# A change to a kernel

A Trainium2 kernel in Tile. Each change is traced through the code before it is run; then its result is given, and at the end why.

## The inputs

The reference program's inputs, by name, type and shape:

~~~text
x: float32 [8, 256, 32, 32]
L0_conv_g1: float32 [256]
L0_conv_b1: float32 [256]
L0_conv_wq: float32 [256, 256]
L0_conv_bq: float32 [256]
L0_conv_wk: float32 [256, 256]
L0_conv_bk: float32 [256]
L0_conv_wv: float32 [1024, 256]
L0_conv_bv: float32 [1024]
L0_conv_wp: float32 [256, 1024]
L0_conv_bp: float32 [256]
L0_conv_g2: float32 [256]
L0_conv_b2: float32 [256]
L0_conv_w1: float32 [1024, 256]
L0_conv_bb1: float32 [1024]
L0_conv_w2: float32 [256, 1024]
L0_conv_bb2: float32 [256]
L1_conv_w1: float32 [64, 256]
L1_conv_bn1_g: float32 [64]
L1_conv_bn1_b: float32 [64]
L1_conv_bn1_m: float32 [64]
L1_conv_bn1_v: float32 [64]
L1_conv_woff: float32 [27, 64, 3, 3]
L1_conv_boff: float32 [27]
L1_conv_w2: float32 [64, 64, 3, 3]
L1_conv_dcn_b: float32 [64]
L1_conv_bn2_g: float32 [64]
L1_conv_bn2_b: float32 [64]
L1_conv_bn2_m: float32 [64]
L1_conv_bn2_v: float32 [64]
L1_conv_w3: float32 [256, 64]
L1_conv_bn3_g: float32 [256]
L1_conv_bn3_b: float32 [256]
L1_conv_bn3_m: float32 [256]
L1_conv_bn3_v: float32 [256]
L2_conv_weights: float32 [256, 256, 3, 3]
L2_conv_gamma: float32 [256]
L2_conv_beta: float32 [256]
L3_conv_w_cv1: float32 [128, 256, 3, 3]
L3_conv_bn1_g: float32 [128]
L3_conv_bn1_b: float32 [128]
L3_conv_bn1_m: float32 [128]
L3_conv_bn1_v: float32 [128]
L3_conv_w_dw: float32 [128, 1, 3, 3]
L3_conv_b_dw: float32 [128]
L3_conv_ln_g: float32 [128]
L3_conv_ln_b: float32 [128]
L3_conv_w_inp: float32 [128, 128]
L3_conv_b_inp: float32 [128]
L3_conv_w_off: float32 [128, 72]
L3_conv_b_off: float32 [72]
L3_conv_w_msk: float32 [128, 36]
L3_conv_b_msk: float32 [36]
L3_conv_w_out: float32 [128, 256]
L3_conv_b_out: float32 [256]
L3_conv_bn2_g: float32 [256]
L3_conv_bn2_b: float32 [256]
L3_conv_bn2_m: float32 [256]
L3_conv_bn2_v: float32 [256]
~~~

## The kernel

This version passes the check below. Parts that the changes do not touch are left out, as marked.

~~~python
from contextlib import ExitStack
import concourse.bass as bass
import concourse.tile as tile
from concourse import mybir
from concourse.masks import make_identity
from concourse._compat import with_exitstack
F32 = mybir.dt.float32
BF16 = mybir.dt.bfloat16
I32 = mybir.dt.int32
I16 = mybir.dt.int16
AF = mybir.ActivationFunctionType
ALU = mybir.AluOpType
AX = mybir.AxisListType
PSUM = bass.MemoryType.PSUM
DRAM = bass.MemoryType.DRAM
P = 128
C = 256
H = W = 32
N = H * W
HALF = N // 2
NT = N // P
# ... lines 22 to 25 left out
PF = 1152
# ... lines 27 to 29 left out
CB = 64
K2 = 9
G3, GC = 4, 32
GK = G3 * K2
VW = W + 2
VF = (H + 4) * VW + 4
SB = 10
SR = SB * 3 * G3
QP = N // 4
# ... lines 39 to 48 left out
BN_L1A, BN_L1B, BN_L1C, BN_L3A, BN_L3B = 0, 1, 2, 4, 5
def interior(flat, rows=H, row0=0):
    o = (row0 + 1) * PW
    return flat[:, o : o + rows * PW].rearrange("c (r w) -> c r w", w=PW)[:, :, 1 : W + 1]
def tap(flat, t, rows, row0):
    o = (row0 + t // 3) * PW + t % 3
    return flat[:, o : o + rows * PW].rearrange("c (r w) -> c r w", w=PW)[:, :, 0:W]
def window(flat, sx, sy, rows=H, row0=0):
    o = (row0 + sy) * VW + sx
    return flat[:, o : o + rows * VW].rearrange("c (r w) -> c r w", w=VW)[:, :, 0:W]
def pixels(ap):
    return ap.rearrange("c (r w) -> c r w", w=W)
@with_exitstack
def conv_seq_kernel(ctx: ExitStack, tc: tile.TileContext, d: dict, out: bass.AP):
    nc = tc.nc
    x_in = d["x"]
    B = x_in.shape[0]
    const = ctx.enter_context(tc.tile_pool(name="const", bufs=1))
    dram = ctx.enter_context(tc.tile_pool(name="dram", bufs=1, space=DRAM))
# ... lines 68 to 70 left out
    ident = const.tile([P, P], F32, name="ident")
# ... lines 72 to 76 left out
    def col(name, i=0, n=1, p=P):
        o = COL[name] + i
        return vec[:p, o : o + n]
    bn_s = const.tile([P, 7], F32, name="bn_s")
# ... lines 81 to 89 left out
    shift_out = const.tile([P, 2], F32, name="shift_out")
# ... lines 91 to 104 left out
        nc.scalar.activation(s, var, AF.Sqrt, bias=eps)
# ... lines 106 to 112 left out
    with ExitStack() as s0:
# ... lines 114 to 166 left out
        def project_qk(b, g, i):
# ... lines 168 to 170 left out
            wt, scale, bias = ((wq, 4.0, bq4), (wk, 1.0, bk1))[which]
            cols = slice(h * HALF, (h + 1) * HALF)
# ... lines 173 to 201 left out
        def enter_max(m):
            b, g, h = m
            q, _ = qks[b, g]
# ... lines 205 to 219 left out
        avs, sums = {}, {}
# ... lines 221 to 247 left out
        def invert(m, i):
            cols = slice(i * P, (i + 1) * P)
            nc.vector.reciprocal(rows[m][:, cols], rows[m][:, cols])
        def scale(m, pair):
# ... lines 252 to 258 left out
        def add_projected(b, g, t, h):
# ... lines 260 to 265 left out
            xs = x[:, t, b, h * HALF : (h + 1) * HALF]
# ... lines 267 to 280 left out
        for n, m in enumerate(blocks):
            b, g, h = m
            t0 = n * NT
            i = groups.index((b, g)) + 1
            nxt = groups[i] if i < len(groups) else None
# ... lines 286 to 318 left out
        with tc.manual_schedule(engines={mybir.EngineType.PE, mybir.EngineType.Activation, mybir.EngineType.DVE, mybir.EngineType.Pool}):
# ... lines 320 to 328 left out
    acc_d = dram.tile([B, P, 2, N], I16, name="acc_d")
    scaling = const.tile([P, 2], F32, name="scaling")
    with ExitStack() as s1_:
# ... lines 332 to 359 left out
        ws = w.tile([P, 2, 9, C], BF16, name="ws")
        xbs = [w.tile([P, 2, PF], BF16, name=f"xb{i}") for i in range(2)]
        for t in xbs:
            nc.gpsimd.memset(t, 0.0)
        sb = s1_.enter_context(tc.tile_pool(name="b_sb", bufs=2))
        hp = s1_.enter_context(tc.tile_pool(name="b_h", bufs=12))
        one = s1_.enter_context(tc.tile_pool(name="b_one", bufs=1))
        gp = s1_.enter_context(tc.tile_pool(name="b_g", bufs=3))
        pm = s1_.enter_context(tc.tile_pool(name="b_pm", bufs=2, space=PSUM))
        po = s1_.enter_context(tc.tile_pool(name="b_po", bufs=1, space=PSUM))
        pl = s1_.enter_context(tc.tile_pool(name="b_pl", bufs=3, space=PSUM))
        px = s1_.enter_context(tc.tile_pool(name="b_px", bufs=1, space=PSUM))
        pc = s1_.enter_context(tc.tile_pool(name="b_pc", bufs=1, space=PSUM))
        def bank():
            return pl.tile([P, 512], F32, name="pl")
        def fold_norm():
            s2, t2 = batch_norm(1, col("g2", 0, 2), col("b2", 0, 2))
# ... lines 377 to 383 left out
            nc.vector.tensor_add(bb1, ps[:, 0:8], col("bb1", 0, 8))
# ... lines 385 to 387 left out
        def signs(t):
            wf = gp.tile([P, 9, C], F32, name="g")
            nc.sync.dma_start(wf, d["l2_w"][t * P : (t + 1) * P])
            nc.scalar.activation(ws[:, t], wf, AF.Sign)
            nc.scalar.activation(wf, wf, AF.Abs)
            size = w.tile([P, C], F32, name=f"size{t}")
            nc.vector.tensor_reduce(size, wf.rearrange("p k o -> p o k"), AX.X, ALU.add)
# ... lines 395 to 402 left out
        def hidden(b, h, ht):
# ... lines 404 to 407 left out
            nc.scalar.activation(hh, ps, AF.Relu, bias=bb1[:, ht : ht + 1])
            nc.vector.tensor_scalar_min(hh, hh, 6.0)
            hids[b, h, ht] = hh
        def mlp_out(b, h, t):
# ... lines 412 to 414 left out
            xs = x[:, t, b, h * HALF : (h + 1) * HALF]
            nc.vector.scalar_tensor_tensor(xs, ps, col("bb2", t), xs, ALU.add, ALU.add)
        def corners(pool, wpool, pos, mask, npts, order):
            shape = [P, NT, npts, 2]
            nc.vector.tensor_scalar(pos, pos, -1.0, float(H), ALU.max, ALU.min)
# ... lines 420 to 426 left out
            nc.vector.tensor_scalar_min(low, low, float(H - 1))
# ... lines 428 to 430 left out
            nc.vector.tensor_scalar(lo, hi, -1.0, 1.0, ALU.mult, ALU.add)
            iy, ix = order
            cell = pool.tile([P, NT, npts], F32, name="cell")
            nc.vector.scalar_tensor_tensor(cell, low[:, :, :, iy], float(PW), low[:, :, :, ix], ALU.mult, ALU.add)
            wts = wpool.tile([P, NT, npts, 4], F32, name="wts")
            wm = pool.tile([P, NT, npts], F32, name="wm")
            for dy, wy in ((0, lo), (1, hi)):
                nc.vector.tensor_mul(wm, wy[:, :, :, iy], mask)
# ... lines 439 to 448 left out
        def reduced(b):
# ... lines 450 to 453 left out
            for h in range(2):
                r = slice(h * CB, (h + 1) * CB)
                nc.scalar.activation(
                    interior(h1, H // 2, h * H // 2), pixels(ps[r, :]), AF.Relu, bias=twice[r, 1:2], scale=twice[r, 0:1],
                )
        def table(b):
            v = one.tile([P, NCH, CB], F32, name="v1")
            for c0, c1_ in ((0, 8), (8, NCH)):
                ps = bank()
                for ch in range(c0, c1_):
                    nc.tensor.transpose(ps[:, (ch - c0) * CB : (ch - c0 + 1) * CB], h1[:, ch * P : (ch + 1) * P], ident[:CB, :CB])
                nc.scalar.copy(v[:, c0:c1_, :].rearrange("p a c -> p (a c)"), ps[:, : (c1_ - c0) * CB])
# ... lines 466 to 468 left out
        def offsets(b):
            offc = one.tile([CB, HALF], F32, name="offc")
            ps = bank()
            for k in range(9):
                for h in range(2):
                    nc.tensor.matmul(
                        ps[32 * h : 32 * h + 32, :], woff[:, k, :], tap(h1, k, H // 2, h * H // 2), start=k == 0, stop=k == 8,
                    )
            nc.scalar.activation(offc, ps[:CB, :], AF.Identity, bias=boff)
            offs[b] = offc
        def places(b):
            offc = offs.pop(b)
            ps = bank()
            for t in range(4):
                nc.tensor.transpose(ps[:, t * CB : (t + 1) * CB], offc[:, t * P : (t + 1) * P], ident[:CB, :CB])
            mask = one.tile([P, NT, K2], F32, name="mask")
            pos = one.tile([P, NT, K2, 2], F32, name="pos")
            for h in range(2):
                off = ps[:, : 4 * CB].rearrange("p (t o) -> p t o", o=CB)[:, :, 32 * h : 32 * h + 27]
                ts = slice(4 * h, 4 * h + 4)
                nc.scalar.activation(mask[:, ts, :], off[:, :, 18:27], AF.Sigmoid)
                nc.vector.tensor_add(pos[:, ts], off[:, :, 0:18].rearrange("p t (k i) -> p t k i", i=2), grid[:, ts])
            cell, wtss[b] = corners(one, sb, pos, mask, K2, (0, 1))
            idxs[b] = sb.tile([P, NT, K2], I32, name="idx")
            nc.vector.tensor_scalar_add(idxs[b], cell, float(PW + 1))
        def gather(b, t):
            g = gp.tile([P, K2, 4 * CB], F32, name="g")
            for k in range(K2):
# ... lines 497 to 502 left out
        def sample(b, t):
            g = gs.pop((b, t))
            gv = g.rearrange("p k (q c) -> p (k q) c", c=CB)
            wt = wtss[b][:, t].rearrange("p k q -> p (k q)").unsqueeze(2).to_broadcast([P, K2 * 4, CB])
            nc.vector.tensor_mul(gv, gv, wt)
            nc.vector.tensor_add(g[:, :, 0 : 2 * CB], g[:, :, 0 : 2 * CB], g[:, :, 2 * CB :])
            s = sb.tile([P, K2, CB], F32, name="samp")
            nc.vector.tensor_add(s, g[:, :, 0:CB], g[:, :, CB : 2 * CB])
            samps[b, t] = s
        def turn(b, t):
            sf = samps.pop((b, t)).rearrange("p k c -> p (k c)")
            if t == 0:
                sts[b] = one.tile([P, 5, N], F32, name="st")
            st = sts[b]
            ps = bank()
            for i in range(4):
                nc.tensor.transpose(ps[:, i * P : (i + 1) * P], sf[:, i * P : (i + 1) * P], ident)
            if t % 4 == 0:
                xcs[b] = px.tile([P, HALF], F32, name="px")
            nc.tensor.transpose(xcs[b][:CB, (t % 4) * P : (t % 4 + 1) * P], sf[:, 512:576], ident)
            nc.scalar.copy(st[:, 0:4, t * P : (t + 1) * P], ps.rearrange("p (i n) -> p i n", n=P))
            if t % 4 == 3:
                nc.scalar.copy(st[:CB, 4, (t // 4) * HALF : (t // 4 + 1) * HALF], xcs.pop(b)[:CB, :])
        h2s = {}
        def contract(b):
            st = sts.pop(b)
# ... lines 529 to 535 left out
            h2s[b] = one.tile([P, HALF], F32, name="h2")
            nc.scalar.activation(h2s[b], ps, AF.Relu, bias=twice[:, 3:4], scale=twice[:, 2:3])
        def expand(b, t):
            h2 = h2s[b]
            pss = [bank() for _ in range(2)]
            for h in range(2):
                r = slice(h * CB, (h + 1) * CB)
                nc.tensor.matmul(pss[h], c3[r, t * P : (t + 1) * P], h2[r, :], start=True, stop=True)
            i = BN_L1C + t
            for h in range(2):
                xs = x[:, t, b, h * HALF : (h + 1) * HALF]
                nc.vector.scalar_tensor_tensor(xs, pss[h], bn_s[:, i : i + 1], xs, ALU.mult, ALU.add)
            xs = x[:, t, b, :]
            nc.scalar.activation(xs, xs, AF.Relu, bias=bn_t[:, i : i + 1])
        def sign(b):
            for t in range(2):
                nc.scalar.activation(interior(xbs[b % 2][:, t, :]), pixels(x[:, t, b, :]), AF.Sign)
        def convolve(b, o, h):
            ps = pc.tile([P, HALF], F32, name="pc")
            n = 0
            for t in range(2):
                for k in range(9):
                    nc.tensor.matmul(
                        ps, ws[:, t, k, o * P : (o + 1) * P], tap(xbs[b % 2][:, t, :], k, H // 2, h * H // 2),
                        start=n == 0, stop=n == 17,
                    )
                    n += 1
            nc.vector.bn_stats(stats[:, 2, o, 2 * b + h, :], ps)
            ac = sb.tile([P, HALF], I16, name="ac", bufs=3)
            nc.scalar.copy(ac, ps)
            nc.sync.dma_start(acc_d[b, :, o, h * HALF : (h + 1) * HALF], ac)
        PERIOD = 85.0
        pieces = []
        def at(time, f, *args):
            pieces.append((time, len(pieces), lambda: f(*args)))
        for b in range(B):
            t0 = b * PERIOD
            for i in range(8):
                at(t0 + 3.5 * i, hidden, b, 0, i)
                at(t0 + 28 + 3.5 * i, hidden, b, 1, i)
            for t in range(2):
                at(t0 + 34 + 7 * t, mlp_out, b, 0, t)
                at(t0 + 60 + 4 * t, mlp_out, b, 1, t)
            at(t0 + 69, reduced, b)
            at(t0 + 72, offsets, b)
            at(t0 + 74, table, b)
            at(t0 + 77, places, b)
            for t in range(NT):
                at(t0 + 80 + 0.01 * t, gather, b, t)
                at(t0 + 98 + 9.9 * t, sample, b, t)
                at(t0 + 104 + 9.9 * t, turn, b, t)
            at(t0 + 178, contract, b)
            for t in range(2):
                at(t0 + 182 + 4 * t, expand, b, t)
            tc0 = ((3.6, 5.6, 6.6)[b] if b < 3 else 8) * PERIOD + (4 + 18 * (b - 3) if b > 2 else 0)
            if b == B - 1:
                tc0 = t0 + 190
            at(tc0 - 2, sign, b)
            for i, (o, h) in enumerate(((0, 0), (0, 1), (1, 0), (1, 1))):
                at(tc0 + (10 if b < 3 else 4.5) * i, convolve, b, o, h)
        with tc.manual_schedule(engines={mybir.EngineType.PE, mybir.EngineType.Activation, mybir.EngineType.DVE, mybir.EngineType.Pool}):
            bb1 = fold_norm()
            sizes = [signs(t) for t in range(2)]
            at(50.0, scale_signs, sizes)
            for _, _, f in sorted(pieces, key=lambda p: p[:2]):
                f()
        s3, t3 = batch_norm(2, col("gamma", 0, 2), col("beta", 0, 2), pre=scaling)
    with ExitStack() as s3_:
        w = s3_.enter_context(tc.tile_pool(name="d_w", bufs=1))
        wc = w.tile([P, 2, 9, P], F32, name="wc")
        nc.sync.dma_start(wc, d["l3_wcv1"].rearrange("(t p) k o -> p t k o", p=P))
        winp = w.tile([P, P], F32, name="winp")
        nc.sync.dma_start(winp, d["l3_winp"])
        wout = w.tile([P, C], F32, name="wout")
        nc.sync.dma_start(wout, d["l3_wout"])
        binp = w.tile([P, 1], F32, name="binp")
        nc.sync.dma_start(binp, d["l3_binp"].unsqueeze(1))
        wom0 = w.tile([P, 3 * GK], F32, name="wom0")
        nc.sync.dma_start(wom0, d["l3_wom"])
        bom0 = w.tile([P, 3 * GK], F32, name="bom0")
        nc.sync.dma_start(bom0, d["l3_bom"].partition_broadcast(P))
        wom = w.tile([P, 3 * GK], F32, name="wom")
        bom = w.tile([P, 3 * GK], F32, name="bom")
        for src, dst in ((wom0, wom), (bom0, bom)):
            for i in range(2):
                nc.vector.tensor_copy(
                    dst[:, i * GK : (i + 1) * GK].rearrange("p (k g) -> p g k", g=G3),
                    src[:, i : 2 * GK : 2].rearrange("p (g k) -> p g k", k=K2),
                )
            nc.vector.tensor_copy(
                dst[:, 2 * GK :].rearrange("p (k g) -> p g k", g=G3), src[:, 2 * GK :].rearrange("p (g k) -> p g k", k=K2),
            )
        center = w.tile([P, P], F32, name="center")
        nc.vector.tensor_scalar_add(center, ident, -1.0 / P)
        mean_w = w.tile([P, 32], F32, name="mean_w")
        nc.vector.memset(mean_w, 1.0 / P)
        ones3 = w.tile([P, P], F32, name="ones3")
# ... lines 633 to 649 stand in the diff
            return pp.tile([P, 512], F32, name="ps")
        group = w.tile([P, G3], F32, name="group")
# ... lines 652 to 810 stand in the diff
        nc.tensor.transpose(ps[:1, :P], most, ident)
        far = const.tile([1, 1], F32, name="far")
        nc.vector.tensor_reduce(far, ps[:1, :P], AX.X, ALU.max)
        nc.vector.tensor_scalar(far, far, 1.0, None, ALU.is_gt)
        flag = const.tile([1, 1], I32, name="flag")
        nc.vector.tensor_copy(flag, far)
    with tc.If(nc.values_load(flag[0:1, 0:1]) > 0):
        with ExitStack() as s3_:
            w = s3_.enter_context(tc.tile_pool(name="d_w", bufs=1))
            wc = w.tile([P, 2, 9, P], F32, name="wc")
            nc.sync.dma_start(wc, d["l3_wcv1"].rearrange("(t p) k o -> p t k o", p=P))
            winp = w.tile([P, P], F32, name="winp")
            nc.sync.dma_start(winp, d["l3_winp"])
            wom = w.tile([P, 3 * GK], F32, name="wom")
            nc.sync.dma_start(wom, d["l3_wom"])
            wout = w.tile([P, C], F32, name="wout")
            nc.sync.dma_start(wout, d["l3_wout"])
            binp = w.tile([1, P], F32, name="binp")
            nc.sync.dma_start(binp, d["l3_binp"].unsqueeze(0))
            inside = w.tile([1, PF], F32, name="inside")
            nc.sync.dma_start(inside, d["inside"].unsqueeze(0))
            bom = w.tile([P, 3 * GK], F32, name="bom")
            nc.sync.dma_start(bom, d["l3_bom"].partition_broadcast(P))
            grid = w.tile([P, NT, GK, 2], F32, name="grid3")
            nc.sync.dma_start(grid, d["grid3"])
            first = w.tile([P, GK], F32, name="first")
            nc.sync.dma_start(first, d["first"].partition_broadcast(P))
            mean_w = w.tile([P, P], F32, name="mean_w")
            nc.vector.memset(mean_w, 1.0 / P)
            xpad = w.tile([P, 2, PF], F32, name="xpad")
            nc.gpsimd.memset(xpad, 0.0)
            h3s = [w.tile([P, PF], F32, name=f"h3_{i}") for i in range(2)]
            for t in h3s:
                nc.gpsimd.memset(t, 0.0)
            sb = s3_.enter_context(tc.tile_pool(name="d_sb", bufs=2))
            one = s3_.enter_context(tc.tile_pool(name="d_one", bufs=1))
            gp = s3_.enter_context(tc.tile_pool(name="d_g", bufs=6))
            pp = s3_.enter_context(tc.tile_pool(name="d_ps", bufs=8, space=PSUM))
            def bank3():
                return pp.tile([P, 512], F32, name="ps")
            def l3_front(b):
                for t in range(2):
                    nc.scalar.copy(interior(xpad[:, t, :]), pixels(x[:, t, b, :]))
                h3 = h3s[b % 2]
                for h in range(2):
                    ps = bank3()
                    n = 0
                    for t in range(2):
                        for k in range(9):
                            nc.tensor.matmul(
                                ps, wc[:, t, k, :], tap(xpad[:, t, :], k, H // 2, h * H // 2), start=n == 0, stop=n == 17,
                            )
                            n += 1
                    nc.scalar.activation(
                        interior(h3, H // 2, h * H // 2), pixels(ps), AF.Silu,
                        bias=bn_t[:, BN_L3A : BN_L3A + 1], scale=bn_s[:, BN_L3A : BN_L3A + 1],
                    )
                v = sb.tile([P, NCH, P], F32, name="v3")
                for c0 in range(0, NCH, 4):
                    c1_ = min(c0 + 4, NCH)
                    ps = bank3()
                    for ch in range(c0, c1_):
                        dst = ps[:, (ch - c0) * P : (ch - c0 + 1) * P]
                        nc.tensor.matmul(dst, h3[:, ch * P : (ch + 1) * P], winp, start=True, stop=False)
                        nc.tensor.matmul(dst, inside[:, ch * P : (ch + 1) * P], binp, start=False, stop=True)
                    nc.vector.tensor_copy(v[:, c0:c1_, :].rearrange("p a c -> p (a c)"), ps[:, : (c1_ - c0) * P])
                table = dram.tile([G3 * TR, 4 * GC], F32, name=f"table3_{b}")
                for g in range(G3):
                    for i, (dy, dx) in enumerate(CORNERS):
                        write_table(table[g * TR : (g + 1) * TR, i * GC : (i + 1) * GC], v[:, :, g * GC : (g + 1) * GC], dy * PW + dx)
                dw = one.tile([P, N], F32, name="dw")
                dwv = pixels(dw)
                nc.vector.tensor_scalar(dwv, tap(h3, 0, H, 0), col("w_dw", 0), col("b_dw"), ALU.mult, ALU.add)
                for k in range(1, 9):
                    nc.vector.scalar_tensor_tensor(dwv, tap(h3, k, H, 0), col("w_dw", k), dwv, ALU.mult, ALU.add)
                ge = one.tile([P, N], F32, name="ge")
                for h in range(2):
                    cols = slice(h * HALF, (h + 1) * HALF)
                    ps = bank3()
                    nc.tensor.matmul(ps, mean_w, dw[:, cols], start=True, stop=True)
                    nc.vector.tensor_sub(dw[:, cols], dw[:, cols], ps)
                    sq = sb.tile([P, HALF], F32, name="sq")
                    nc.scalar.activation(sq, dw[:, cols], AF.Square)
                    ps = bank3()
                    nc.tensor.matmul(ps, mean_w, sq, start=True, stop=True)
                    nc.scalar.activation(sq, ps, AF.Sqrt, bias=eps)
                    nc.vector.reciprocal(sq, sq)
                    nc.vector.tensor_mul(dw[:, cols], dw[:, cols], sq)
                nc.scalar.activation(ge, dw, AF.Gelu, bias=col("ln_b"), scale=col("ln_g"))
                om = one.tile([P, NT, 3 * GK], F32, name="om")
                for h in range(2):
                    ps = bank3()
                    for t in range(4):
                        nc.tensor.matmul(
                            ps[:, t * 108 : (t + 1) * 108], ge[:, (4 * h + t) * P : (4 * h + t + 1) * P], wom, start=True, stop=True,
                        )
                    nc.vector.tensor_add(
                        om[:, 4 * h : 4 * h + 4, :], ps[:, :432].rearrange("p (t o) -> p t o", o=108),
                        bom.unsqueeze(1).to_broadcast([P, 4, 108]),
                    )
                mask = one.tile([P, NT, GK], F32, name="mask")
                top = one.tile([P, NT, G3], F32, name="top")
                for t in range(NT):
                    mt = om[:, t, 2 * GK :].rearrange("p (g k) -> p g k", k=K2)
                    nc.vector.tensor_reduce(top[:, t, :], mt, AX.X, ALU.max)
                    nc.vector.tensor_sub(
                        mask[:, t, :].rearrange("p (g k) -> p g k", k=K2), mt, top[:, t, :].unsqueeze(2).to_broadcast([P, G3, K2]),
                    )
                nc.scalar.activation(mask, mask, AF.Exp)
                mv_ = mask.rearrange("p t (g k) -> p (t g) k", k=K2)
                tv = top.rearrange("p t g -> p (t g)")
                nc.vector.tensor_reduce(tv, mv_, AX.X, ALU.add)
                nc.vector.reciprocal(tv, tv)
                nc.vector.tensor_mul(mv_, mv_, tv.unsqueeze(2).to_broadcast([P, NT * G3, K2]))
                pos = one.tile([P, NT, GK, 2], F32, name="pos")
                nc.vector.tensor_add(pos, om[:, :, 0 : 2 * GK].rearrange("p t (k i) -> p t k i", i=2), grid)
                cell, wts = corners(one, sb, pos, mask, GK, (1, 0))
                idx = sb.tile([P, NT, GK], I32, name="idx")
                nc.vector.tensor_add(idx, cell, first.unsqueeze(1).to_broadcast([P, NT, GK]))
                return table, idx, wts
            def l3_back(b, table, idx, wts):
                for h in range(2):
                    psT = bank3()
                    for tt in range(4):
                        t = 4 * h + tt
                        o = sb.tile([P, G3, GC], F32, name="o")
                        for g in range(G3):
                            gt = gp.tile([P, K2, 4 * GC], F32, name="g")
                            for k in range(K2):
                                nc.gpsimd.indirect_dma_start(
                                    out=gt[:, k, :], out_offset=None, in_=table,
                                    in_offset=bass.IndirectOffsetOnAxis(ap=idx[:, t, g * K2 + k : g * K2 + k + 1], axis=0),
                                )
                            gv = gt.rearrange("p k (q c) -> p (k q) c", c=GC)
                            wt = wts[:, t, g * K2 : (g + 1) * K2, :].rearrange("p k q -> p (k q)")
                            nc.vector.tensor_mul(gv, gv, wt.unsqueeze(2).to_broadcast([P, K2 * 4, GC]))
                            nc.vector.tensor_reduce(o[:, g, :], gv.rearrange("p n c -> p c n"), AX.X, ALU.add)
                        nc.tensor.transpose(psT[:, tt * P : (tt + 1) * P], o.rearrange("p g c -> p (g c)"), ident)
                    oT = sb.tile([P, HALF], F32, name="oT")
                    nc.scalar.copy(oT, psT)
                    res = sb.tile([P, 2, HALF], F32, name="res")
                    for t in range(2):
                        ps = bank3()
                        nc.tensor.matmul(ps, wout[:, t * P : (t + 1) * P], oT, start=True, stop=True)
                        i = BN_L3B + t
                        nc.scalar.activation(res[:, t, :], ps, AF.Silu, bias=shift_out[:, t : t + 1], scale=bn_s[:, i : i + 1])
                    nc.vector.tensor_add(res, res, x[:, :, b, h * HALF : (h + 1) * HALF])
                    nc.sync.dma_start(
                        out[b].rearrange("(t p) h w -> p t (h w)", p=P)[:, :, h * HALF : (h + 1) * HALF], res,
                    )
            ahead = l3_front(0)
            for b in range(B):
                front = l3_front(b + 1) if b + 1 < B else None
                l3_back(b, *ahead)
                ahead = front
def _layout(inputs):
# ... lines 967 to 977 left out
    def cols(a, n):
# ... lines 979 to 981 left out
    def folded(letter):
        return np.concatenate(
            [cols(l1["bn1_" + letter], 1), cols(l1["bn2_" + letter], 1), cols(l1["bn3_" + letter], 2),
             cols(l3["bn1_" + letter], 1), cols(l3["bn2_" + letter], 2)], 1)
    packed = {
        "g1": cols(l0["g1"], 2), "b1": cols(l0["b1"], 2), "bq": cols(heads32(l0["bq"]), 4), "bk": cols(heads32(l0["bk"]), 4),
        "bp": cols(l0["bp"], 2), "g2": cols(l0["g2"], 2), "b2": cols(l0["b2"], 2), "bb1": cols(l0["bb1"], 8),
        "bb2": cols(l0["bb2"], 2), "bn_g": folded("g"), "bn_b": folded("b"), "bn_m": folded("m"), "bn_v": folded("v"),
        "boff": cols(l1["boff"], 1), "dcn_b": cols(l1["dcn_b"], 1), "gamma": cols(l2["gamma"], 2), "beta": cols(l2["beta"], 2),
        "b_dw": cols(l3["b_dw"], 1), "ln_g": cols(l3["ln_g"], 1), "ln_b": cols(l3["ln_b"], 1),
        "w_dw": l3["w_dw"].reshape(P, 9), "b_out": cols(l3["b_out"], 2),
    }
    pix = np.arange(N).reshape(NT, P).T
    row, column = pix // W, pix % W
    k = np.arange(K2)
    grid1 = np.stack([row[:, :, None] - 1 + k // 3, column[:, :, None] - 1 + k % 3], -1).astype(f)
    grid3 = np.stack([column[:, :, None] - 1 + k // 3, row[:, :, None] - 1 + k % 3], -1).astype(f)
    inside = np.zeros(PF, f)
    inside[: 34 * PW].reshape(34, PW)[1:33, 1:33] = 1.0
    first = (np.repeat(np.arange(G3), K2) * TR + PW + 1).astype(f)
    a = {
# ... lines 1003 to 1013 left out
        "vec": np.concatenate([packed[name] for name, _ in _COLS], 1),
        "grid1": grid1, "grid3": np.tile(grid3, (1, 1, G3, 1)), "inside": inside, "first": first,
# ... lines 1016 to 1031 left out
~~~

## The check

Each version is built for the chip and then run in the instruction-level simulator with its race detector on. The run must end, and the outputs must be finite and agree with the reference within bounds. A version can fail by a data race, a semaphore race, a deadlock, NaN or inf, wrong values, a read of memory that it has not written, or a refusal by the build. The simulator fills memory that was never written with NaN and refuses most reads of bytes that still belong to an earlier tile. Tile gives a tile its slot at its first write; tiles of one tag take their slots in the order in which the code first writes them, while other ready work may be reordered; a deadlock over slots is found when the kernel is built.

## Change 1, to the kernel above

~~~diff
--- before.py
+++ after.py
@@ -633,17 +633,17 @@
         nc.vector.memset(ones3, 1.0)
         identb = w.tile([P, P], BF16, name="identb")
         nc.vector.tensor_copy(identb, ident)
-        xpad = w.tile([P, 2, PF], F32, name="xpad")
-        nc.gpsimd.memset(xpad, 0.0)
+        xpads = [w.tile([P, 2, PF], F32, name=f"xpad{i}") for i in range(2)]
         h3s = [w.tile([P, PF], F32, name=f"h3_{i}") for i in range(2)]
         v3s = [w.tile([P, VF], F32, name=f"v3_{i}") for i in range(2)]
-        for t in h3s + v3s:
+        for t in xpads + h3s + v3s:
             nc.gpsimd.memset(t, 0.0)
         largest = w.tile([P, B], F32, name="largest")
         sb = s3_.enter_context(tc.tile_pool(name="d_sb", bufs=2))
         one = s3_.enter_context(tc.tile_pool(name="d_one", bufs=1))
         gp = s3_.enter_context(tc.tile_pool(name="d_g", bufs=4))
-        pp = s3_.enter_context(tc.tile_pool(name="d_ps", bufs=2, space=PSUM))
+        pp = s3_.enter_context(tc.tile_pool(name="d_ps", bufs=1, space=PSUM))
+        pc = s3_.enter_context(tc.tile_pool(name="d_pc", bufs=1, space=PSUM))
         pw = s3_.enter_context(tc.tile_pool(name="d_pw", bufs=2, space=PSUM))
         pa = s3_.enter_context(tc.tile_pool(name="d_pa", bufs=1, space=PSUM))
         def bank3():
@@ -652,159 +652,229 @@
         nc.vector.tensor_reduce(group, ident.rearrange("p (g c) -> p g c", c=GC), AX.X, ALU.add)
         sel = w.tile([SR, SB, P], BF16, name="sel")
         for s in range(SB):
-            spread = sb.tile([P, SB, 3, G3], F32, name="spread")
+            spread = one.tile([P, SB, 3, G3], F32, name="spread")
             nc.vector.memset(spread, 0.0)
             nc.vector.tensor_copy(spread[:, s], group.unsqueeze(1).to_broadcast([P, 3, G3]))
             ps = bank3()
             nc.tensor.transpose(ps[:SR, :P], spread.rearrange("p s q g -> p (s q g)"), ident)
             nc.vector.tensor_copy(sel[:, s, :], ps[:SR, :P])
-        def front(b):
-            ac = sb.tile([P, 2, N], I16, name="ac")
-            nc.sync.dma_start(ac, acc_d[b])
-            for t in range(2):
-                xs = x[:, t, b, :]
-                nc.vector.scalar_tensor_tensor(xs, ac[:, t, :], s3[:, t : t + 1], xs, ALU.mult, ALU.add)
-                nc.vector.tensor_scalar_add(xs, xs, t3[:, t : t + 1])
-                nc.scalar.copy(interior(xpad[:, t, :]), pixels(xs))
-            h3, v3 = h3s[b % 2], v3s[b % 2]
-            for h in range(2):
-                ps = bank3()
-                n = 0
-                for t in range(2):
-                    for k in range(9):
-                        nc.tensor.matmul(
-                            ps, wc[:, t, k, :], tap(xpad[:, t, :], k, H // 2, h * H // 2), start=n == 0, stop=n == 17,
-                        )
-                        n += 1
+        convs, dws, sqs, rss, oms, hats, masks, tops, wss, mxs, pts, partss, wTs, accs, sums3, held = ({} for _ in range(16))
+        def settle(b, t):
+            if t == 0:
+                accs[b] = one.tile([P, 2, N], I16, name="ac")
+                nc.sync.dma_start(accs[b], acc_d[b])
+            xs = x[:, t, b, :]
+            nc.vector.scalar_tensor_tensor(xs, accs[b][:, t, :], s3[:, t : t + 1], xs, ALU.mult, ALU.add)
+            nc.scalar.activation(xs, xs, AF.Identity, bias=t3[:, t : t + 1])
+            nc.scalar.copy(interior(xpads[b % 2][:, t, :]), pixels(xs))
+        def convolve3(b, h, i):
+            if i == 0:
+                convs[b, h] = pc.tile([P, HALF], F32, name="pc")
+            ps = convs[b, h]
+            for n in range(3 * i, 3 * i + 3):
+                t, k = divmod(n, 9)
+                nc.tensor.matmul(
+                    ps, wc[:, t, k, :], tap(xpads[b % 2][:, t, :], k, H // 2, h * H // 2), start=n == 0, stop=n == 17,
+                )
+            if i == 5:
                 nc.scalar.activation(
-                    interior(h3, H // 2, h * H // 2), pixels(ps), AF.Silu,
+                    interior(h3s[b % 2], H // 2, h * H // 2), pixels(convs.pop((b, h))), AF.Silu,
                     bias=bn_t[:, BN_L3A : BN_L3A + 1], scale=bn_s[:, BN_L3A : BN_L3A + 1],
                 )
-            for h in range(2):
-                ps = bank3()
-                nc.tensor.matmul(ps, winp, tap(h3, 4, H // 2, h * H // 2), start=True, stop=True)
-                nc.scalar.activation(window(v3, 2, 2, H // 2, h * H // 2), pixels(ps), AF.Identity, bias=binp)
-            dw = one.tile([P, N], F32, name="dw")
-            dwv = pixels(dw)
-            nc.vector.tensor_scalar(dwv, tap(h3, 0, H, 0), col("w_dw", 0), col("b_dw"), ALU.mult, ALU.add)
-            for k in range(1, 9):
+        def values3(b, h):
+            ps = bank3()
+            nc.tensor.matmul(ps, winp, tap(h3s[b % 2], 4, H // 2, h * H // 2), start=True, stop=True)
+            nc.scalar.activation(window(v3s[b % 2], 2, 2, H // 2, h * H // 2), pixels(ps), AF.Identity, bias=binp)
+        def depthwise(b, k):
+            h3 = h3s[b % 2]
+            if k == 0:
+                dws[b] = one.tile([P, N], F32, name="dw")
+                nc.vector.tensor_scalar(pixels(dws[b]), tap(h3, 0, H, 0), col("w_dw", 0), col("b_dw"), ALU.mult, ALU.add)
+            else:
+                dwv = pixels(dws[b])
                 nc.vector.scalar_tensor_tensor(dwv, tap(h3, k, H, 0), col("w_dw", k), dwv, ALU.mult, ALU.add)
-            ce = one.tile([P, N], F32, name="ce")
-            sq = one.tile([P, N], F32, name="sq")
-            for h in range(2):
-                cols = slice(h * HALF, (h + 1) * HALF)
-                ps = bank3()
-                nc.tensor.matmul(ps, center, dw[:, cols], start=True, stop=True)
-                nc.scalar.copy(ce[:, cols], ps)
-                nc.scalar.activation(sq[:, cols], ps, AF.Square)
+        def centered(b, h):
+            if h == 0:
+                sqs[b] = one.tile([P, N], F32, name="sq")
+            cols = slice(h * HALF, (h + 1) * HALF)
+            ps = bank3()
+            nc.tensor.matmul(ps, center, dws[b][:, cols], start=True, stop=True)
+            nc.scalar.copy(dws[b][:, cols], ps)
+            nc.scalar.activation(sqs[b][:, cols], ps, AF.Square)
+        def deviation(b):
+            sq = sqs.pop(b)
             ps = bank3()
             for j in range(4):
                 nc.tensor.matmul(ps[32 * j : 32 * j + 32, :QP], mean_w, sq[:, j * QP : (j + 1) * QP], start=True, stop=True)
             rs = one.tile([P, QP], F32, name="rs")
             nc.scalar.activation(rs, ps[:, :QP], AF.Sqrt, bias=eps)
             nc.vector.reciprocal(rs, rs)
-            for j in range(4):
-                ps = bank3()
-                nc.tensor.matmul(ps[:, :QP], ones3[32 * j : 32 * j + 1, :], rs[32 * j : 32 * j + 1, :], start=True, stop=True)
-                cols = slice(j * QP, (j + 1) * QP)
-                nc.vector.tensor_mul(ce[:, cols], ps[:, :QP], ce[:, cols])
-            ge = dw
-            nc.scalar.activation(ge, ce, AF.Gelu, bias=col("ln_b"), scale=col("ln_g"))
-            om = one.tile([P, NT, 3 * GK], F32, name="om")
-            for h in range(2):
-                ps = bank3()
-                for t in range(4):
-                    nc.tensor.matmul(
-                        ps[:, t * 108 : (t + 1) * 108], ge[:, (4 * h + t) * P : (4 * h + t + 1) * P], wom, start=True, stop=True,
-                    )
-                nc.vector.tensor_add(
-                    om[:, 4 * h : 4 * h + 4, :], ps[:, :432].rearrange("p (t o) -> p t o", o=108),
-                    bom.unsqueeze(1).to_broadcast([P, 4, 108]),
+            rss[b] = rs
+        def normalise(b, h):
+            rs, cols = rss[b], slice(h * HALF, (h + 1) * HALF)
+            ps = bank3()
+            for i in range(2):
+                r = 32 * (2 * h + i)
+                nc.tensor.matmul(ps[:, i * QP : (i + 1) * QP], ones3[r : r + 1, :], rs[r : r + 1, :], start=True, stop=True)
+            nc.vector.tensor_mul(dws[b][:, cols], ps, dws[b][:, cols])
+        def gelu(b):
+            nc.scalar.activation(dws[b], dws[b], AF.Gelu, bias=col("ln_b"), scale=col("ln_g"))
+        def offsets3(b, h):
+            if h == 0:
+                oms[b] = one.tile([P, NT, 3 * GK], F32, name="om")
+            ps = bank3()
+            for t in range(4):
+                nc.tensor.matmul(
+                    ps[:, t * 108 : (t + 1) * 108], dws[b][:, (4 * h + t) * P : (4 * h + t + 1) * P], wom, start=True, stop=True,
                 )
-            off = om[:, :, : 2 * GK]
+            nc.vector.tensor_add(
+                oms[b][:, 4 * h : 4 * h + 4, :], ps[:, :432].rearrange("p (t o) -> p t o", o=108),
+                bom.unsqueeze(1).to_broadcast([P, 4, 108]),
+            )
+        def by_point(ap):
+            return ap.rearrange("p t (k g) -> p t k g", g=G3)
+        def by_group(ap):
+            return ap.rearrange("p t (k g) -> p t g k", g=G3)
+        def exponent(b):
+            off, mt = oms[b][:, :, : 2 * GK], oms[b][:, :, 2 * GK :]
+            tops[b] = one.tile([P, NT, G3], F32, name="top")
+            masks[b] = one.tile([P, NT, GK], F32, name="mask")
+            nc.vector.tensor_reduce(tops[b], by_group(mt), AX.X, ALU.max)
+            nc.vector.tensor_sub(by_point(masks[b]), by_point(mt), tops[b].unsqueeze(2).to_broadcast([P, NT, K2, G3]))
+            nc.scalar.activation(masks[b], masks[b], AF.Exp)
             hat = one.tile([P, 3, NT, 2 * GK], F32, name="hat")
+            nc.scalar.activation(hat[:, 1], off, AF.Abs)
             nc.scalar.activation(hat[:, 0], off, AF.Relu, scale=-1.0)
             nc.scalar.activation(hat[:, 2], off, AF.Relu)
-            nc.scalar.activation(hat[:, 1], off, AF.Abs)
+            hats[b] = hat
+        def softmax3(b):
+            top, mk = tops.pop(b), by_point(masks[b])
+            nc.vector.tensor_reduce(top, by_group(masks[b]), AX.X, ALU.add)
+            nc.vector.reciprocal(top, top)
+            nc.vector.tensor_mul(mk, mk, top.unsqueeze(2).to_broadcast([P, NT, K2, G3]))
+        def middle(b):
+            hat = hats[b]
             nc.vector.tensor_reduce(largest[:, b : b + 1], hat[:, 1].rearrange("p t o -> p (t o)"), AX.X, ALU.max)
             nc.vector.tensor_scalar(hat[:, 1], hat[:, 1], -1.0, 1.0, ALU.mult, ALU.add)
-            mt = om[:, :, 2 * GK :].rearrange("p t (k g) -> p t k g", g=G3)
-            top = one.tile([P, NT, G3], F32, name="top")
-            mask = one.tile([P, NT, GK], F32, name="mask")
-            mk = mask.rearrange("p t (k g) -> p t k g", g=G3)
-            tb = top.unsqueeze(2).to_broadcast([P, NT, K2, G3])
-            nc.vector.tensor_reduce(top, mt.rearrange("p t k g -> p t g k"), AX.X, ALU.max)
-            nc.vector.tensor_sub(mk, mt, tb)
-            nc.scalar.activation(mask, mask, AF.Exp)
-            nc.vector.tensor_reduce(top, mk.rearrange("p t k g -> p t g k"), AX.X, ALU.add)
-            nc.vector.reciprocal(top, top)
-            nc.vector.tensor_mul(mk, mk, tb)
-            ws = one.tile([P, NT, 5, 5 * G3], F32, name="ws")
-            nc.vector.memset(ws, 0.0)
-            mx = one.tile([P, 3, NT, GK], F32, name="mx")
-            nc.vector.tensor_mul(mx, hat[:, :, :, :GK], mask.unsqueeze(1).to_broadcast([P, 3, NT, GK]))
-            for i in range(3):
-                pt = one.tile([P, 3, NT, GK], F32, name="pt", bufs=2)
-                nc.vector.tensor_mul(pt, hat[:, :, :, GK:], mx[:, i].unsqueeze(1).to_broadcast([P, 3, NT, GK]))
-                for j in range(3):
-                    win = ws[:, :, i : i + 3, j * G3 : (j + 3) * G3]
-                    nc.vector.tensor_add(win, win, pt[:, j].rearrange("p t (a c) -> p t a c", a=3))
-            parts = one.tile([P, NT, 25, 3, G3], BF16, name="parts")
-            wv_ = ws.rearrange("p t a (c g) -> p t (a c) g", g=G3)
-            for i in range(3):
-                nc.scalar.copy(parts[:, :, :, i, :], wv_)
-                if i < 2:
-                    nc.vector.tensor_sub(wv_, wv_, parts[:, :, :, i, :])
-            wT = sb.tile([SR, 3, N], BF16, name="wT")
-            pf = parts.rearrange("p t s q g -> p t (s q g)")
-            for i in range(3):
-                r = SR if i < 2 else 300 - 2 * SR
-                ps = pp.tile([P, N], BF16, name="ps")
-                for t in range(NT):
-                    nc.tensor.transpose(ps[:r, t * P : (t + 1) * P], pf[:, t, i * SR : i * SR + r], identb)
-                nc.scalar.copy(wT[:r, i, :], ps[:r, :])
-            return v3, wT
-        def back(b, v3, wT):
-            acc = pa.tile([P, N], F32, name="acc")
-            part = sb.tile([P, N], F32, name="part")
-            on_pe = [s for s in range(25) if s % 5 in (1, 3)]
-            on_pool = [s for s in range(25) if s not in on_pe]
-            held = None
-            for s in range(25):
-                i, r = divmod(s, SB)
-                k = SR if i < 2 else 300 - 2 * SR
-                ps = pw.tile([P, N], F32, name="pw")
-                for h in range(2):
-                    cols = slice(h * HALF, (h + 1) * HALF)
-                    nc.tensor.matmul(ps[:, cols], sel[:k, r, :], wT[:k, i, cols], start=True, stop=True)
-                pr = gp.tile([P, N], F32, name="pr")
-                nc.vector.tensor_mul(pixels(pr), pixels(ps), window(v3, s // 5, s % 5))
-                if s in on_pe:
-                    for h in range(2):
-                        cols = slice(h * HALF, (h + 1) * HALF)
-                        nc.tensor.matmul(acc[:, cols], ident, pr[:, cols], start=s == on_pe[0], stop=s == on_pe[-1])
-                elif s == on_pool[0]:
-                    held = pr
-                elif s == on_pool[1]:
-                    nc.gpsimd.tensor_add(part, held, pr)
-                else:
-                    nc.gpsimd.tensor_add(part, part, pr)
-            nc.vector.tensor_add(part, acc, part)
+            wss[b] = one.tile([P, NT, 5, 5 * G3], F32, name="ws")
+            nc.gpsimd.memset(wss[b], 0.0)
+            mxs[b] = one.tile([P, 3, NT, GK], F32, name="mx")
+        def by_x(b):
+            nc.vector.tensor_mul(mxs[b], hats[b][:, :, :, :GK], masks[b].unsqueeze(1).to_broadcast([P, 3, NT, GK]))
+        def by_xy(b, i):
+            pts[b] = one.tile([P, 3, NT, GK], F32, name="pt")
+            nc.vector.tensor_mul(pts[b], hats[b][:, :, :, GK:], mxs[b][:, i].unsqueeze(1).to_broadcast([P, 3, NT, GK]))
+        def place(b, i, j):
+            win = wss[b][:, :, i : i + 3, j * G3 : (j + 3) * G3]
+            nc.vector.tensor_add(win, win, pts[b][:, j].rearrange("p t (a c) -> p t a c", a=3))
+        def cut(b, i):
+            if i == 0:
+                partss[b] = one.tile([P, NT, 25, 3, G3], BF16, name="parts")
+            wv_ = wss[b].rearrange("p t a (c g) -> p t (a c) g", g=G3)
+            nc.scalar.copy(partss[b][:, :, :, i, :], wv_)
+            if i < 2:
+                nc.vector.tensor_sub(wv_, wv_, partss[b][:, :, :, i, :])
+        def turn3(b, i):
+            if i == 0:
+                wTs[b] = sb.tile([SR, 3, N], BF16, name="wT")
+            pf = partss[b].rearrange("p t s q g -> p t (s q g)")
+            r = SR if i < 2 else 300 - 2 * SR
+            ps = pp.tile([P, N], BF16, name="ps")
+            for t in range(NT):
+                nc.tensor.transpose(ps[:r, t * P : (t + 1) * P], pf[:, t, i * SR : i * SR + r], identb)
+            nc.scalar.copy(wTs[b][:r, i, :], ps[:r, :])
+        ON_PE = [s for s in range(25) if s % 3 == 1]
+        weights3, prods = {}, {}
+        def spread3(b, s):
+            i, r = divmod(s, SB)
+            k = SR if i < 2 else 300 - 2 * SR
+            ps = pw.tile([P, N], F32, name="pw")
             for h in range(2):
                 cols = slice(h * HALF, (h + 1) * HALF)
-                res = sb.tile([P, 2, HALF], F32, name="res")
-                for t in range(2):
-                    ps = bank3()
-                    nc.tensor.matmul(ps, wout[:, t * P : (t + 1) * P], part[:, cols], start=True, stop=True)
-                    i = BN_L3B + t
-                    nc.scalar.activation(res[:, t, :], ps, AF.Silu, bias=shift_out[:, t : t + 1], scale=bn_s[:, i : i + 1])
+                nc.tensor.matmul(ps[:, cols], sel[:k, r, :], wTs[b][:k, i, cols], start=True, stop=True)
+            weights3[b, s] = ps
+        def product(b, s):
+            pr = gp.tile([P, N], F32, name="pr")
+            nc.vector.tensor_mul(pixels(pr), pixels(weights3.pop((b, s))), window(v3s[b % 2], s // 5, s % 5))
+            if s in ON_PE:
+                prods[b, s] = pr
+            elif b not in held and b not in sums3:
+                held[b] = pr
+            elif b not in sums3:
+                sums3[b] = sb.tile([P, N], F32, name="part")
+                nc.gpsimd.tensor_add(sums3[b], held[b], pr)
+            else:
+                nc.gpsimd.tensor_add(sums3[b], sums3[b], pr)
+        sums_pe = {}
+        def accumulate(b, s):
+            if s == ON_PE[0]:
+                sums_pe[b] = pa.tile([P, N], F32, name="acc")
+            pr = prods.pop((b, s))
+            for h in range(2):
+                cols = slice(h * HALF, (h + 1) * HALF)
+                nc.tensor.matmul(sums_pe[b][:, cols], ident, pr[:, cols], start=s == ON_PE[0], stop=s == ON_PE[-1])
+        def join(b):
+            nc.vector.tensor_add(sums3[b], sums_pe.pop(b), sums3[b])
+        ress = {}
+        def finish(b, h, t):
+            cols = slice(h * HALF, (h + 1) * HALF)
+            if t == 0:
+                ress[b, h] = sb.tile([P, 2, HALF], F32, name="res")
+            res = ress[b, h]
+            ps = bank3()
+            nc.tensor.matmul(ps, wout[:, t * P : (t + 1) * P], sums3[b][:, cols], start=True, stop=True)
+            i = BN_L3B + t
+            nc.scalar.activation(res[:, t, :], ps, AF.Silu, bias=shift_out[:, t : t + 1], scale=bn_s[:, i : i + 1])
+            if t == 1:
                 nc.gpsimd.tensor_add(res, res, x[:, :, b, cols])
                 nc.sync.dma_start(out[b].rearrange("(t p) h w -> p t (h w)", p=P)[:, :, cols], res)
-        ahead = front(0)
+        TURN = 76.0
+        pieces = []
+        def at(time, f, *args):
+            pieces.append((time, len(pieces), lambda: f(*args)))
         for b in range(B):
-            nxt = front(b + 1) if b + 1 < B else None
-            back(b, *ahead)
-            ahead = nxt
+            t0 = b * TURN
+            for t in range(2):
+                at(t0 - 2 * TURN - 8 + 3 * t, settle, b, t)
+            for h in range(2):
+                for i in range(6):
+                    at(t0 - 2 * TURN + 6.2 * (6 * h + i), convolve3, b, h, i)
+                at(t0 - TURN + 2 + 3 * h, values3, b, h)
+            a0 = t0 - TURN
+            for k in range(9):
+                at(a0 + 1.5 + 3 * k, depthwise, b, k)
+            for h in range(2):
+                at(a0 + 29 + 2 * h, centered, b, h)
+            at(a0 + 34, deviation, b)
+            for h in range(2):
+                at(a0 + 40 + 2 * h, normalise, b, h)
+            at(a0 + 42.5, gelu, b)
+            for h in range(2):
+                at(a0 + 46 + 2 * h, offsets3, b, h)
+            at(a0 + 48.5, exponent, b)
+            at(a0 + 51, middle, b)
+            at(a0 + 53, softmax3, b)
+            at(a0 + 54.5, by_x, b)
+            for i in range(3):
+                at(a0 + 56 + 4 * i, by_xy, b, i)
+                for j in range(3):
+                    at(a0 + 57 + 4 * i + j, place, b, i, j)
+            for i in range(3):
+                at(a0 + 69 + 1.2 * i, cut, b, i)
+                at(a0 + 72.5 + 1.2 * i, turn3, b, i)
+            for s in range(25):
+                tp = t0 + (0.6 + 2.8 * s if s < 10 else 28.5 + 1.95 * (s - 10) if s < 20 else 49.2 + 4.4 * (s - 20))
+                at(tp - 1.5, spread3, b, s)
+                at(tp, product, b, s)
+                if s in ON_PE:
+                    at(tp + 3, accumulate, b, s)
+            at(t0 + TURN - 3, join, b)
+            for h in range(2):
+                for t in range(2):
+                    at(t0 + TURN + 0.5 + 4 * h + 2 * t, finish, b, h, t)
+        with tc.manual_schedule(engines={mybir.EngineType.PE, mybir.EngineType.Activation, mybir.EngineType.DVE, mybir.EngineType.Pool}):
+            for _, _, f in sorted(pieces, key=lambda p: p[:2]):
+                f()
         most = w.tile([P, 1], F32, name="most")
         nc.vector.tensor_reduce(most, largest, AX.X, ALU.max)
         ps = bank3()
~~~

### Trace

1. Hunks in order.
- Hunk 1: `xpad` becomes two `xpads`, both memset. `pp` drops from 2 bufs to 1. A new PSUM pool `d_pc` has 1 buf.
- Hunk 2a: `spread` moves to `one`. `front` and `back` are split into timed pieces, sorted and emitted under `manual_schedule`.
- Hunk 2b: the `t3` add becomes a ScalarE Identity. `ce` is dropped and `dws` is updated in place. `ac` moves to `one`, `pt` goes to 1 buf, and the `ws` memset moves to GpSimd.
- Hunk 2c: `normalise` puts two matmuls into one `bank3()` tile. `ON_PE` becomes `s % 3 == 1`.

2. PSUM banks. Tag `ps` holds [P,512] F32 or [P,N] BF16, 2 KiB each, so 1 bank. `pc` takes 1 bank, `pw` 2 × 4 KiB = 4 banks and `acc` 2 banks. The total is 1+1+4+2 = 8, which fits exactly.

3. SBUF change per partition.
- Added: the second `xpad`, 2·1152·4 = 9216 B.
- Removed: `ce` 4096, one `ac` 4096, one `pt` 3·8·36·4 = 3456, one `spread` 480, together 12128 B.
- The footprint shrinks by about 2.9 KiB.

4. Does the single `ps` slot close a cycle? Each `bank3()` user among the pieces writes its tile and reads it inside one piece: `values3`, `centered`, `deviation`, `normalise`, `offsets3`, `turn3`, `finish`. The release depends only on instructions emitted before the next allocation, so no cycle forms.

5. `pc` slot. `convolve3(b,0,i)` runs at t0−152+6.2i, and i=5 (offset 31) holds the Silu read. h=1 starts at 37.2 and ends at 68.2. Image b+1 starts at 76. One tile is live at a time. n runs 0..17 with `start=n == 0` and `stop=n == 17`, in a bank no other tile uses.

6. Persistent double buffers, with times relative to t0(b).
- `xpads[b%2]`: written at −160 and −157, read from −152 to −83.8. Image b+2 rewrites it at −8.
- `h3s[b%2]`: written at −121 and −83.8, read by `values3` at −74 and −71 and by `depthwise` from −74.5 to −50.5. Image b+2 writes at +31.
- `v3s[b%2]`: written at −74 and −71, read by `product` from 0.6 to 49.2+17.6 = 66.8. Image b+2 writes at 152−74 = 78.
- Every read sees its own image.

7. Tags in `one`, relative to a0.
- `dw` lives from 1.5 to 48, and the next starts at 77.5.
- `sq` 29–34, `rs` 34–42, `om` 46–48.5, `top` 48.5–53, `mask` 48.5–54.5, `hat` 48.5–64, `mx` 54.5–64.
- `pt`: `by_xy(i)` at 56, 60, 64, and its `place` reads at 57–59, 61–63, 65–67. Each tile is finished before the next.
- `ws` 51–71.4. `parts` is written from 69 to 71.4 and read from 72.5 to 74.9.
- `ac` is loaded and read by both `settle` pieces within 3 units.
- `middle` (51) takes `largest` from `hat[:, 1]` before turning it into 1−|off|, the old order.

8. Two-buf tags.
- `wT(b)` is written at t0−3.5..−1.1 and read from `spread3` at t0−0.9 to t0+65.3.
- `part(b)` is made at the second product off PE: s=0 is held, s=1 is in `ON_PE`, so s=2 at t0+6.2. It is last read at t0+82.5, and b+2 needs the slot at t0+158.2.
- `res(b,0)` spans 76.5–78.5 and `res(b,1)` spans 80.5–82.5.
- Two slots suffice for each.

9. `pw` and `pr` pressure.
- Product spacing is at least 1.95, and `spread3` leads by 1.5, so at most two `pw` tiles are live.
- `held[b]` from s=0 lives until s=2. `pr` of s=1 (3.4) is consumed at 6.4, so three tiles are live at 6.2, within 4 bufs.
- In the dense part, s=13 is at 34.35 and is accumulated at 37.35, with s=14 at 36.3 between. Two or three are live.
- `acc(b)` starts at 6.4, ends with s=22 at 61, and is joined at 73.
- `ON_PE` = 1,4,…,22 plus the other 17 covers all 25 taps. The two halves of `acc` sit in separate banks, so their `start` flags do not clear each other's bits.

10. In-place `centered`. The matmul reads `dws[b][:, cols]`, then `nc.scalar.copy(dws[b][:, cols], ps)` overwrites the same columns. The copy reads `ps`, so it follows the matmul. `center` mixes partitions only, so the other half is untouched. Gelu in place on `dws` is elementwise. The `t3[:, t : t + 1]` bias is a [P,1] operand on a ScalarE activation, which is legal. The GpSimd memset targets SBUF.

11. `deviation` writes `ps[32 * j : 32 * j + 32, :QP]` from the 128-row `mean_w`. These are four column tiles on disjoint quadrants. The Trainium skill, TensorE page, gives the output's start partition as the column tile, and its PSUM page allows different column tiles in one bank. This closes.

12. `normalise`: do its two matmuls conflict? The line is `nc.tensor.matmul(ps[:, i * QP : (i + 1) * QP], ones3[r : r + 1, :], rs[r : r + 1, :], start=True, stop=True)` with `r = 32 * (2 * h + i)`.
- h=0, i=0: operands start at partition 0, output columns 0–255, bytes 0–1023.
- h=0, i=1: operands start at partition 32, columns 256–511, bytes 1024–2047.
- h=1: partitions 64 and 96, with the same two column ranges.
- K is 1 and the operand start partition is the row tile, so the two matmuls use different row tiles.
- Both write all 128 partitions, so all four quadrants, of one 2 KiB bank.
- The values would be right if serialized: each `start=True` clears bits only and overwrites its own columns.

13. What orders the pair? The old loop took `ps = bank3()` inside `for j in range(4)`, so each row tile had its own tile, and two live tiles never share a bank. The new code takes `bank3()` once, outside `for i in range(2)`. The two outputs are disjoint slices of one tile's bank, and nothing is emitted between them. Tile gives two TensorE instructions queue order only. The Trainium skill, PSUM page, states that different row tiles may not access one bank at the same time, that software must synchronize them, and that such writes raise the collision error. Matmuls on distinct row groups run concurrently, starting a few ns apart. With 256 columns each, the two writes overlap in the bank. This is a PSUM bank conflict that nothing orders.

14. Other places with several matmuls in one bank.
- `offsets3` and `turn3` use 128-row operands from partition 0.
- `spread3` uses `sel[:k]` from partition 0, with each half in its own bank.
- None of these crosses row tiles.
- The lines of `bank3`'s definition beyond its return are not printed and do not decide this.

15. Weighing. Space, slots, lifetimes and values close in steps 2 to 11, so a refusal for space or a deadlock is not expected. The one fault found is in steps 12 and 13, and it is present on every schedule. It is first met at `normalise(0, 0)`, time a0+40, where the row tiles at partitions 0 and 32 write the same bank back to back. The forecast is a data race of the PSUM bank-conflict kind. A builder refusal of the same pair is the less likely form.

Verdict before the run: it fails with a data race (chance of passing: 17 in 100).

### Result

The version failed with a data race.

~~~text
PsumBankConflict: PSUM bank conflict (core 0): PE WRITE(ps_26298) and the earlier PE WRITE(ps_26298) both use PSUM bank 0, partitions 0-31, and nothing orders them: the earlier instruction is PE instruction #10424 and engine PE is only synchronized with PE instructions through #10420. PSUM collision: two Tensor Engine matmuls from different row tiles (stationary operands at SBUF partitions 0 and 32, tiling mode 32x128) write the same PSUM bank quadrant (partitions 0-127 and 0-127) without ordering. The PE array runs different row tiles of one tiling mode concurrently; on trn2 this is NRT error 1004 (PSUM_COLLISION) at 4 or more fp32 columns per matmul and silently wrong sums at 1-2 columns.
Prior Instruction I-26299 :  PE Matmult wait:S[DVE_49]>=3429 out=[dt.float32@ps_26298_set:[[512, 128], [1, 256]]] in=[dt.float32@rs_26291_set:[[256, 1], [1, 256]], dt.float32@ones3_26082_set:[[128, 1], [1, 128]]] start_tensor_calc=True stop_tensor_calc=True tile_size=(32, 128) tile_position=(0, 0) 
Current Instruction I-26300 :  PE Matmult out=[dt.float32@ps_26298_set+256:[[512, 128], [1, 256]]] in=[dt.float32@rs_26291_set+8192:[[256, 1], [1, 256]], dt.float32@ones3_26082_set+4096:[[128, 1], [1, 128]]] start_tensor_calc=True stop_tensor_calc=True tile_size=(32, 128) tile_position=(32, 0)  update:S[PE_49]+=5
~~~

## Trying a fix

Steps 12 and 13 found this: I-26299 and I-26300 are `normalise`'s two matmuls, row tiles 0 and 32, sharing bank 0 through ps_26298. A repair must order the pair; one `bank3()` tile and one multiply per row tile do that. No other printed place repeats it.

~~~diff
--- before.py
+++ after.py
@@ -712,10 +712,11 @@
             rss[b] = rs
         def normalise(b, h):
-            rs, cols = rss[b], slice(h * HALF, (h + 1) * HALF)
-            ps = bank3()
+            rs = rss[b]
             for i in range(2):
-                r = 32 * (2 * h + i)
-                nc.tensor.matmul(ps[:, i * QP : (i + 1) * QP], ones3[r : r + 1, :], rs[r : r + 1, :], start=True, stop=True)
-            nc.vector.tensor_mul(dws[b][:, cols], ps, dws[b][:, cols])
+                j = 2 * h + i
+                r, cols = 32 * j, slice(j * QP, (j + 1) * QP)
+                ps = bank3()
+                nc.tensor.matmul(ps[:, :QP], ones3[r : r + 1, :], rs[r : r + 1, :], start=True, stop=True)
+                nc.vector.tensor_mul(dws[b][:, cols], ps[:, :QP], dws[b][:, cols])
         def gelu(b):
             nc.scalar.activation(dws[b], dws[b], AF.Gelu, bias=col("ln_b"), scale=col("ln_g"))
~~~

With `pp` at one buffer, the second row tile's matmul takes the slot only after the vector multiply has read the first, and that multiply waited for the first matmul, so the pair is ordered. Each multiply is emitted before the next allocation, so no slot cycle arises, and the bank count stays eight. The four `QP` column ranges cover the same 1024 columns. The remaining risk is a later fault that the early stop hid. Chance of passing: 88 in 100.

The patched version passed the check.

The run confirms that the fault is cured: the check, with its race detector on, now passes (the patched version was not run on a chip). Two row tiles no longer write the bank unordered. The try's "must order the pair" is too strict: row tiles that write separate banks need no order. Given up are the one joint multiply per `normalise` call and any overlap of its two matmuls; the rest of the change stays, its hunks tested only together. No printed line shows another place to mend.

## Why change 1 failed

The rule that decides the case stands in the Trainium skill, "PSUM — Partial Sum Buffer": different row tiles of one tiling mode may not write one PSUM bank quadrant at the same time, whichever columns they write, and software must order them. A chip would be harmed too, with error 1004 at 4 or more columns (not run). In the passing kernel a tile per row tile protected these lines: live tiles had separate banks, and reuse of a slot waited for the multiply.

The trace in hindsight. Steps 12 and 13 decided it, and they hold. The run settles the doubt of step 15: the simulator reported the pair, the build did not refuse it.

Step 9 counts loosely in "Two or three are live": by the listed times, `pr` of s=13 is made at 34.35 and accumulated at 37.35, and only s=14 (36.3) falls between, which makes two. The times only sort the pieces, so an unfinished Pool add may still hold an earlier `pr`.

The byte counts of step 3 and the offsets of step 6 come from printed lines and recount correctly, except that 12128 − 9216 = 2912 B is about 2.8 KiB, not 2.9. Step 14 is false in saying that part of `bank3` is not printed: its `def` line ends hunk 1 and the return is the next line, so the definition is whole. Step 4 lists `turn3` among the `bank3()` users, but `turn3` calls `pp.tile` directly; it shares the tag `ps`, so the slot argument stands. No second fault showed; the patched version keeps the single `ps` slot and the 8-bank total.

To carry over. When a change merges several matmuls into one PSUM tile, list the start partition of each matmul's operands: short-K operands that start at different multiples of 32 are different row tiles and, in one tiling mode, must not write the same PSUM bank quadrant without ordering, even on disjoint columns.
